# A change to a kernel

A Trainium2 kernel in raw Bass. Each change is traced through the code before it is run; then its result is given, and at the end why.

## The inputs

From the reference program:

~~~python
kernel_name = 'mk_adaln_ffn_d2_seqx_r2_a3fd0e'
~~~

The reference program's inputs, by name, type and shape:

~~~text
x: float32 [32, 128, 2048]
itok_B_3_7: int32 [32]
itok_B_0_7: int32 [32]
itok_B_2182_4065: int32 [32]
_lenS: int32 [32]
L0_cond_A: float32 [8, 2048, 16]
L0_cond_B: float32 [8, 16, 2048]
L0_ffn_up: float32 [16, 128, 512]
L0_ffn_down: float32 [16, 512, 128]
L0_ffn_perm: int32 [2048]
L1_cond_W_sess: float32 [8, 128, 256]
L1_cond_b_sess: float32 [8, 256]
L1_cond_W2: float32 [256, 128]
L1_cond_b2: float32 [128]
L1_ffn_qweight: int32 [2048, 1536]
L1_ffn_weight_scale: float32 [2048, 1]
L1_ffn_weight_zero_point: float32 [2048, 1]
L1_ffn_bias: float32 [2048]
~~~

## The kernel

This version passes the check below. Parts that the changes do not touch are left out, as marked.

~~~python
from contextlib import ExitStack
import numpy as np
import concourse.bass as bass
from concourse import mybir
F32 = mybir.dt.float32
F32R = mybir.dt.float32r
BF16 = mybir.dt.bfloat16
F16 = mybir.dt.float16
I32 = mybir.dt.int32
ALU = mybir.AluOpType
ACT = mybir.ActivationFunctionType
P = 128
B, C, D = 32, 128, 2048
NA, R = 8, 16
H, M = 16, 512
NS, HID = 8, 256
NK = D // P
GB = 4
GT = GB * C
NG = B // GB
HQ = 4
NQ = H // HQ
MT = M // P
KG = 7 * R
NIT = NQ * NG
STEPS = NIT * HQ
UNROLL = 8
LAST = STEPS // UNROLL
AHEAD = 2
KC = NK // HQ
CREDIT = 1
def earlier(i, k, lag):
    i2, k2 = i + (k - lag) // UNROLL, (k - lag) % UNROLL
    if isinstance(i, int) and not 0 <= i2 < LAST:
        return None
    return i2, k2
# ... lines 37 to 55 left out
def wait(engine, sem, count):
    if not (isinstance(count, int) and count <= 0):
        engine.wait_ge(sem, count)
def build(nc, xT, adown, bdown, up, down, w_sess, b_sess, w2, b2, qw, dense, perm, perm_row,
          adapter, session, chan_len, time_len, ident, expand, rows, out):
    with ExitStack() as top:
        def sem(name):
            return top.enter_context(nc.semaphore(name))
        def sb(ctx, name, shape, dt):
            return ctx.enter_context(nc.sbuf_tensor(name, shape, dt))
        g_dram = nc.dram_tensor("g_parts", [H, 3, R, NA, M], BF16).ap()
        bx_dram = nc.dram_tensor("bx_parts", [NG, P, GT], BF16).ap()
        ws_dram = nc.dram_tensor("ws_parts", [NS * C + 1, 2 * HID], F32).ap()
        y_dram = nc.dram_tensor("y_rows", [NIT, P, HQ, GT], F32).ap()
        x1_dram = nc.dram_tensor("x1_rows", [NG * D, GT], F32).ap()
        ident_sb = sb(top, "ident_sb", [P, P], F32)
        rows_sb = sb(top, "rows_sb", [P, 2], F32)
        perm_sb = sb(top, "perm_sb", [P, NK], I32)
        shift = sb(top, "shift", [P, NK], I32)
        ysum = sb(top, "ysum", [P, STEPS], F32)
        dense_sb = sb(top, "dense_sb", [P, 3, NK], F32)
        nzero = sb(top, "nzero", [P, NK], F32)
        ones = sb(top, "ones", [P, P], F32)
        ytot = sb(top, "ytot", [P, B], F32)
        st01 = ExitStack()
# ... lines 81 to 92 left out
        psum = top.enter_context(nc.psum_tensor("psum", [P, 8, 512], F32))
# ... lines 94 to 121 left out
        s_tot = sem("y_totals")
# ... lines 123 to 173 left out
        stq = ExitStack()
        qraw = [sb(stq, f"qraw{n}", [P, D], I32) for n in range(2)]
        stq.close()
        std.close()
        sb(stq, "under_qraw2", [P, (2 * HQ * MT * P - D)], F32)
        qraw.append(sb(stq, "qraw2", [P, D], I32))
        stq.close()
        st1.close()
        st01.close()
        U = [psum[:, 0:2, :], psum[:, 2:4, :]]
        DN, TX, YP, TY = (psum[:, b, :] for b in range(4, 8))
# ... lines 185 to 190 left out
        s_seen = sem("pool_waited")
# ... lines 192 to 212 left out
        st2 = ExitStack()
        q_sb = sb(st2, "q_sb", [P, NK, D], F32R)
        sum_sb = sb(st2, "sum_sb", [P, NG, GT], F32)
        yr = sb(st2, "yr", [P, 4, GT], F32)
        yh = sb(st2, "yh", [P, 4, GT], F32R)
        yl = sb(st2, "yl", [P, 4, GT], F32R)
        sdiag = sb(st2, "sdiag", [P, 2, GB, P], F32)
        dt_ = sb(st2, "dense_t", [P, 8, GT], F32)
        x1r = sb(st2, "x1r", [P, 4, GT], F32)
        st2.close()
        s_ph2 = sem("stage1_done")
        s_q = [sem(f"q_rows_loaded{n}") for n in range(3)]
        s_qb = sem("q_bits")
        s_qf = sem("q_ready")
        s_sd = sem("sum_diag")
        s_sm = sem("sum_product")
        s_se = sem("sum_copied")
        s_yld = [sem(f"y_loaded{n}") for n in range(4)]
        s_yh = sem("y_high")
        s_ysp = sem("y_split")
        s_yu = sem("y_used")
        s_x1l = [sem(f"x1_loaded{n}") for n in range(4)]
        s_acc = sem("dense_product")
        s_t = sem("zero_point_applied")
        s_du = sem("scale_applied")
        s_o = sem("out_ready")
        s_os = [sem(f"out_stored{n}") for n in range(8)]
        block = top.enter_context(nc.Block())
        SMALL = 16 * 13
        def wait_y_used(eng, g, half, k):
            hh = 2 * g + half
            if k >= 4:
                wait(eng, s_yu, hh * (NK - 1) + k - 3)
            elif not (isinstance(hh, int) and hh == 0):
                if k < 3:
                    eng.wait_ge(s_yu, (hh - 1) * (NK - 1) + k + NK - 3)
                else:
                    eng.wait_ge(s_acc, hh * 8)
        def store_first_bx(eng, g):
            for lo, part in ((0, 0), (32, 1), (64, 2), (96, 0)):
                eng.dma_start(bx_dram[g, lo:lo + 32, :], bxp[lo:lo + 32, part, :]).then_inc(s_bst, 16)
        def wait_stage1_stores(eng):
            eng.wait_ge(s_yst, 16 * (STEPS - UNROLL) + CREDIT)
            for n in range(2):
                eng.wait_ge(s_ytail[n], 16 * UNROLL // 2)
            for par in range(2):
                eng.wait_ge(s_x1st[par], 16 * HQ * NIT // 2)
        def enter_stage1(eng):
            eng.wait_ge(s_ph1, 4)
        @block.sync
        def _(sp):
# ... lines 264 to 305 left out
                def iteration(j, par):
                    it = NG * q + 2 * j + par
                    ahead = q == 0 and not (isinstance(j, int) and j == NG // 2 - 1)
                    if ahead:
                        for c in range(1 if isinstance(it, int) and it == 0 else 0, HQ):
                            load_chunk(it + AHEAD, c)
                    if not (isinstance(j, int) and it == NIT - 1):
                        last = isinstance(j, int) and j == NG // 2 - 1 and par == 1
                        load_bx((2 * j + par + 1) % NG, 1 - par, 2 * HQ * it, 0 if q or last else 64 * it)
# ... lines 315 to 336 left out
            def load_half(g, half):
                for k in range(NK):
                    n = k % 4
                    it = g + NG * (k // HQ)
                    it = it if isinstance(it, int) else sp.snap(it)
                    wait(sp, s_ysp, (2 * g + half) * NK + k - 3)
                    sp.dma_start(yr[:, n, :],
                                 y_dram[bass.ds(it, 1), :, k % HQ, :].rearrange("o p t -> (o p) t")).then_inc(s_yld[n], 16)
                    if 6 <= k < 14 and not (isinstance(g, int) and g == 0 and half == 0):
                        load_x1(g, half, k - 6)
            def load_x1(g, half, n):
                row = g * D + (half - 1) * 8 * P + n * P
                row = row if isinstance(row, int) else sp.snap(row)
                if n == 0 and isinstance(g, int):
                    sp.wait_ge(s_qf, NK)
                wait(sp, s_o, (2 * g + half - 1) * 8 + n - 3)
                sp.dma_start(x1r[:, n % 4, :], x1_dram[bass.ds(row, P), :]).then_inc(s_x1l[n % 4], 16)
            load_half(0, 0)
            load_half(0, 1)
            with sp.Fori(1, NG) as g:
                load_half(g, 0)
                load_half(g, 1)
            for n in range(8):
                load_x1(NG, 0, n)
            for n in range(8):
                sp.wait_ge(s_os[n], 16 * NG * 2)
        @block.gpsimd
        def _(pool):
            pool.wait_ge(s_perm, 16)
            for k in range(NK):
                nc.gpsimd.indirect_dma_start(
                    arow[:, k, :], None, adown[:],
                    bass.IndirectOffsetOnAxis(ap=perm_sb[:, k:k + 1], axis=0)).then_inc(s_apg, 16)
            pool.wait_ge(s_apg, 16 * NK)
            pool.wait_ge(s_tab, 1)
# ... lines 372 to 379 left out
            def gather_w(it, par, n):
                nc.gpsimd.tensor_copy(sw_idx[:, par, :], w_idx[:, bass.ds(it, 1), :].rearrange("p o h -> p (o h)")).then_inc(s_idx, 1)
                pool.wait_ge(s_idx, n)
                pool.sem_inc(s_seen, 1)
                for b in range(GB):
                    nc.gpsimd.indirect_dma_start(
                        ws[:, par, b, :, :].rearrange("p x h -> p (x h)").bitcast(F32), None, ws_dram[:],
                        bass.IndirectOffsetOnAxis(ap=sw_idx[:, par, b:b + 1], axis=0)).then_inc(s_wld[par], 16)
# ... lines 388 to 429 left out
            def iteration(it, par, quad, group):
# ... lines 431 to 436 left out
                if not (isinstance(it, int) and it >= NIT - 2):
                    pool.wait_ge(s_tx, HQ * (it + 1))
                    pool.wait_ge(s_x1st[par], 16 * HQ * ((it - par) // 2 + 1))
                    pool.sem_inc(s_seen, 1)
                    gather_x(it + 2, par, 2 * it + 4)
                if not (isinstance(it, int) and it == NIT - 1):
                    wait(pool, s_m1, HQ * it)
                    pool.sem_inc(s_seen, 1)
                    gather_w(it + 1, 1 - par, 2 * it + 5 if not (isinstance(it, int) and it >= NIT - 2) else 2 * NIT)
            def gather_q(k):
                nc.gpsimd.indirect_dma_start(
                    qraw[k % 3][:], None, qw[:],
                    bass.IndirectOffsetOnAxis(ap=perm_sb[:, k:k + 1], axis=0)).then_inc(s_q[k % 3], 16)
            for q in range(NQ):
                def pair(j):
                    for par in range(2):
                        it = NG * q + 2 * j + par
                        final = isinstance(j, int) and j == NG // 2 - 1
                        iteration(it, par, q if final and par == 1 else None,
                                  it + AHEAD if q == 0 and not final else None)
# ... lines 457 to 459 left out
                if q == NQ - 1:
                    pool.wait_ge(s_dld, H)
                    gather_q(0)
                    gather_q(1)
                pair(NG // 2 - 1)
            gather_q(2)
            pool.sem_inc(s_ph2, 1)
            pool.wait_ge(s_ph2, 4)
            for k in range(3, NK):
                pool.wait_ge(s_qf, k - 2)
                gather_q(k)
            with pool.Fori(0, 2 * NG) as hh:
                for n in range(8):
                    row = pool.snap(hh * 8 * P + n * P)
                    pool.wait_ge(s_o, hh * 8 + n + 1)
                    pool.sem_inc(s_seen, 1)
                    pool.dma_start(out[bass.ds(row, P), :], dt_[:, n, :]).then_inc(s_os[n], 16)
        @block.tensor
        def _(pe):
# ... lines 479 to 641 left out
            for g in range(NG):
                pe.wait_ge(s_sd, g + 2)
                nc.tensor.matmul(psum[:, g, :], ones[:], sdiag[:, g % 2, :, :].rearrange("p b t -> p (b t)"),
                                 start=True, stop=True).then_inc(s_sm, 1)
            def dense_group(g):
                for half in range(2):
                    for k in range(NK):
                        pe.wait_ge(s_qf, k + 1)
                        pe.wait_ge(s_ysp, g * 2 * NK + half * NK + k + 1)
                        for n in range(8):
                            if k == 0:
                                if half == 0 and isinstance(g, int):
                                    pe.wait_ge(s_se, n + 1)
                                else:
                                    pe.wait_ge(s_t, g * NK + half * 8 + n - 7)
                            col = (half * 8 + n) * P
                            nc.tensor.matmul(psum[:, n, :], q_sb[:, k, col:col + P], yh[:, k % 4, :],
                                             start=(k == 0), stop=False)
                            mm = nc.tensor.matmul(psum[:, n, :], q_sb[:, k, col:col + P], yl[:, k % 4, :],
                                                  start=False, stop=(k == NK - 1))
                            if k == NK - 1:
                                mm.then_inc(s_acc, 1)
                            elif n == 7:
                                mm.then_inc(s_yu, 1)
            dense_group(0)
            with pe.Fori(1, NG) as g:
                dense_group(g)
        @block.scalar
        def _(act):
            for dst, src in ((ad_i, adapter), (rows_sb, rows), (expand_sb, expand), (se_i, session),
                             (cl_i, chan_len), (tl_i, time_len), (ident_sb, ident), (b2_sb, b2)):
                act.dma_start(dst[:], src[:]).then_inc(s_small, 16)
            act.dma_start(pr_i[:], perm_row[:]).then_inc(s_small, 16)
            act.dma_start(bs_sb[:].rearrange("p a b -> p (a b)"), b_sess[:]).then_inc(s_small, 16)
            act.dma_start(dense_sb[:].rearrange("p a b -> p (a b)"), dense[:]).then_inc(s_small, 16)
            act.dma_start(w2raw[:].rearrange("p a b -> p (a b)"), w2[:]).then_inc(s_small, 16)
            act.dma_start(wraw[:], w_sess[:].rearrange("(s c) h -> c s h", c=C)).then_inc(s_small, 16)
# ... lines 679 to 787 left out
            def unpack(k):
                act.wait_ge(s_qb, k + 1)
                nc.scalar.activation(q_sb[:, k, :], qraw[k % 3][:], ACT.Copy).then_inc(s_qf, 1)
            def y_high(g, half, k):
                act.wait_ge(s_yld[k % 4], 16 * (8 * g + 4 * half + k // 4 + 1))
                wait_y_used(act, g, half, k)
                nc.scalar.activation(yh[:, k % 4, :], yr[:, k % 4, :], ACT.Copy).then_inc(s_yh, 1)
            def scale(g, half):
                for n in range(8):
                    nn = 8 * (1 - half) + n
                    act.wait_ge(s_t, (2 * g + half - 1) * 8 + n + 1)
                    nc.scalar.activation(dt_[:, n, :], dt_[:, n, :], ACT.Identity, bias=dense_sb[:, 2, nn:nn + 1],
                                         scale=dense_sb[:, 0, nn:nn + 1]).then_inc(s_du, 1)
            def half_group(g, half):
                for k in range(3):
                    y_high(g, half, k)
                scale(g, half)
                for k in range(3, NK):
                    y_high(g, half, k)
            unpack(0)
            unpack(1)
            for bank in range(NG):
                act.wait_ge(s_sm, bank + 1)
                nc.scalar.activation(sum_sb[:, bank, :], psum[:, bank, :], ACT.Copy).then_inc(s_se, 1)
            for k in range(NK):
                if 2 <= k + 1 < NK:
                    unpack(k + 1)
                y_high(0, 0, k)
            half_group(0, 1)
            with act.Fori(1, NG) as g:
                half_group(g, 0)
                half_group(g, 1)
            scale(NG, 0)
        @block.vector
        def _(dve):
            done = 0
            def own(instruction):
                nonlocal done
                done += 1
                instruction.then_inc(s_dv, 1)
# ... lines 828 to 830 left out
            def tables():
# ... lines 832 to 846 left out
                own(v.tensor_scalar(nzero[:], dense_sb[:, 1, :], -1.0, None, ALU.mult))
# ... lines 848 to 926 left out
            def low(par, slot, done_sem):
                v.tensor_tensor(al[:, par, slot, :, :], raw[:, slot, :, :],
                                ah[:, par, slot, :, :].bitcast(F32), ALU.subtract).then_inc(done_sem, 1)
            def bits(k):
                dve.wait_ge(s_q[k % 3], 16 * (k // 3 + 1))
                v.tensor_scalar(qraw[k % 3][:], qraw[k % 3][:], shift[:, k:k + 1], 63,
                                ALU.logical_shift_right, ALU.bitwise_and).then_inc(s_qb, 1)
            def step(i, k, group):
# ... lines 935 to 937 left out
                def mask():
                    v3 = UNROLL * ym_item[0] + ym_item[1]
                    dve.wait_ge(s_yb, v3 + 1)
                    wait(dve, s_ty, v3)
                    b = UNROLL * (ym_item[0] % (NG // 2)) + ym_item[1]
                    v.scalar_tensor_tensor(ym[:], permrow_f[:, bass.ds(ym_item[0] // (NG // 2) * HQ * P, HQ * P)],
                                           time_f[:, bass.ds(b, 1)], yb[:], ALU.is_lt, ALU.mult,
                                           accum_out=ysum[:, bass.ds(v3, 1)]).then_inc(s_ym, 1)
                def mixer_parts():
                    v2 = UNROLL * m2[0] + m2[1]
                    dve.wait_ge(s_gl1, v2 + 1)
                    wait(dve, s_m2, v2 + CREDIT)
                    v.tensor_copy(mh[:], raw[:, 2, :, :]).then_inc(s_gh1, 1)
                    dve.wait_ge(s_gh1, v2 + 1)
                    v.tensor_tensor(ml[:], raw[:, 2, :, :], mh[:].bitcast(F32), ALU.subtract).then_inc(s_gs1, 1)
# ... lines 953 to 957 left out
                else:
# ... lines 959 to 961 left out
                    if k >= 6:
                        bits(k - 6)
# ... lines 964 to 992 left out
            v.memset(ones[:], 1.0).then_inc(s_sd, 1)
            n_tot = 0
            ys = ysum[:].rearrange("p (q b) -> p q b", b=B)
            for a, b in ((ys[:, 0, :], ys[:, 1, :]), (ytot[:], ys[:, 2, :]), (ytot[:], ys[:, 3, :])):
                v.tensor_tensor(ytot[:], a, b, ALU.add).then_inc(s_tot, 1)
                n_tot += 1
                dve.wait_ge(s_tot, n_tot)
            dve.wait_ge(s_ph2, 4)
            for g in range(NG):
                wait(dve, s_sm, g - 1)
                for b in range(GB):
                    a = v.tensor_scalar(sdiag[:, g % 2, b, :], ident_sb[:], ytot[:, g * GB + b:g * GB + b + 1], None, ALU.mult)
                a.then_inc(s_sd, 1)
            bits(2)
            def y_low(g, half, k):
                dve.wait_ge(s_yh, (2 * g + half) * NK + k + 1)
                v.tensor_tensor(yl[:, k % 4, :], yr[:, k % 4, :], yh[:, k % 4, :].bitcast(F32),
                                ALU.subtract).then_inc(s_ysp, 1)
            def zero_point(g, half):
                last_g = g - 1 if half == 0 else g
                for n in range(8):
                    nn = 8 * (1 - half) + n
                    dve.wait_ge(s_acc, (2 * g + half - 1) * 8 + n + 1)
                    wait(dve, s_os[n], 16 * (2 * g + half - 1))
                    v.scalar_tensor_tensor(dt_[:, n, :], sum_sb[:, bass.ds(last_g, 1), :].rearrange("p o t -> p (o t)"),
                                           nzero[:, nn:nn + 1], psum[:, n, :], ALU.mult, ALU.add).then_inc(s_t, 1)
            def add_x1(g, half, n):
                e = (2 * g + half - 1) * 8 + n
                dve.wait_ge(s_du, e + 1)
                dve.wait_ge(s_x1l[n % 4], 16 * (2 * (2 * g + half - 1) + n // 4 + 1))
                v.tensor_tensor(dt_[:, n, :], dt_[:, n, :], x1r[:, n % 4, :], ALU.add).then_inc(s_o, 1)
            def half_group(g, half):
                for k in range(3):
                    y_low(g, half, k)
                zero_point(g, half)
                for k in range(3, NK):
                    y_low(g, half, k)
                    if 5 <= k < 13:
                        add_x1(g, half, k - 5)
            for k in range(NK):
                if 3 <= k + 2 < NK:
                    bits(k + 2)
                y_low(0, 0, k)
            half_group(0, 1)
            with dve.Fori(1, NG) as g:
                half_group(g, 0)
                half_group(g, 1)
            zero_point(NG, 0)
            for n in range(8):
                add_x1(NG, 0, n)
def kernel(x, itok_B_3_7, itok_B_0_7, itok_B_2182_4065, _lenS, L0_cond_A, L0_cond_B, L0_ffn_up, L0_ffn_down,
# ... lines 1044 to 1050 left out
    def columns(a):
        return np.asarray(a).reshape(NK, P).T
# ... lines 1053 to 1080 left out
    args = {name: nc.dram_tensor(name, a.shape, mybir.dt.from_np(a.dtype), kind="ExternalInput").ap()
            for name, a in arrays.items()}
    out = nc.dram_tensor("out", [NG * D, GT], F32, kind="ExternalOutput").ap()
# ... lines 1084 to 1087 left out
~~~

## The check

Each version is built for the chip and then run in the instruction-level simulator with its race detector on. The run must end, and the outputs must be finite and agree with the reference within bounds. A version can fail by a data race, a semaphore race, a deadlock, NaN or inf, wrong values, a read of memory that it has not written, or a refusal by the build. The simulator fills memory that was never written with NaN and refuses most reads of bytes that still belong to an earlier tile.

## Change 1, to the kernel above

~~~diff
--- before.py
+++ after.py
@@ -7,6 +7,7 @@
 BF16 = mybir.dt.bfloat16
 F16 = mybir.dt.float16
 I32 = mybir.dt.int32
+I8 = mybir.dt.int8
 ALU = mybir.AluOpType
 ACT = mybir.ActivationFunctionType
 P = 128
@@ -29,6 +30,20 @@
 AHEAD = 2
 KC = NK // HQ
 CREDIT = 1
+NP = NG // 2
+NB = 8
+HK = NK // 2
+HD = D // 2
+PRODUCTS = 7
+SLOTS = PRODUCTS * HK
+SUMS = ((1, 0, 1), (0,), (2, 3, 1), (3,), (0, 3, 0), (1, 3, 0), (0, 2, 0))
+QROWS = ((1, 1), (1, 0), (0, 0), (0, 1))
+QPLACE = (0, 6, 2, 5)
+QMADE = {1: (1, 6, 0, 0), 3: (3, 5, 2, 0), 4: (4, 2, 0, 0), 5: (5, 5, 0, 1), 6: (6, 6, 2, 1)}
+ACT_OUT = {0: 0, 1: 1, 3: 2}
+DVE_OUT = {2: 0, 4: 1, 5: 2, 6: 3}
+RAWS = 8
+QF = 4
 def earlier(i, k, lag):
     i2, k2 = i + (k - lag) // UNROLL, (k - lag) % UNROLL
     if isinstance(i, int) and not 0 <= i2 < LAST:
@@ -68,6 +83,8 @@
         ws_dram = nc.dram_tensor("ws_parts", [NS * C + 1, 2 * HID], F32).ap()
         y_dram = nc.dram_tensor("y_rows", [NIT, P, HQ, GT], F32).ap()
         x1_dram = nc.dram_tensor("x1_rows", [NG * D, GT], F32).ap()
+        tot_dram = nc.dram_tensor("y_tot", [B * P], F32).ap()
+        qhalf = qw.rearrange("k (h n) -> (k h) n", h=2)
         ident_sb = sb(top, "ident_sb", [P, P], F32)
         rows_sb = sb(top, "rows_sb", [P, 2], F32)
         perm_sb = sb(top, "perm_sb", [P, NK], I32)
@@ -75,8 +92,9 @@
         ysum = sb(top, "ysum", [P, STEPS], F32)
         dense_sb = sb(top, "dense_sb", [P, 3, NK], F32)
         nzero = sb(top, "nzero", [P, NK], F32)
-        ones = sb(top, "ones", [P, P], F32)
+        qidx = sb(top, "qidx", [P, 2, NK], I32)
         ytot = sb(top, "ytot", [P, B], F32)
+        yturn = sb(top, "yturn", [P, B], F32)
         st01 = ExitStack()
         x_idx = sb(st01, "x_idx", [P, NIT, HQ], I32)
         w_idx = sb(st01, "w_idx", [P, NIT, GB], I32)
@@ -172,12 +190,9 @@
         draw = sb(stc, "draw", [P, HQ, MT * P], F32)
         stc.close()
         stq = ExitStack()
-        qraw = [sb(stq, f"qraw{n}", [P, D], I32) for n in range(2)]
+        qraw = sb(stq, "qraw", [P, 3, HD], I32)
         stq.close()
         std.close()
-        sb(stq, "under_qraw2", [P, (2 * HQ * MT * P - D)], F32)
-        qraw.append(sb(stq, "qraw2", [P, D], I32))
-        stq.close()
         st1.close()
         st01.close()
         U = [psum[:, 0:2, :], psum[:, 2:4, :]]
@@ -211,43 +226,83 @@
         s_yst = sem("y_stored")
         s_ytail = [sem(f"y_tail_stored{n}") for n in range(2)]
         st2 = ExitStack()
-        q_sb = sb(st2, "q_sb", [P, NK, D], F32R)
-        sum_sb = sb(st2, "sum_sb", [P, NG, GT], F32)
-        yr = sb(st2, "yr", [P, 4, GT], F32)
+        qi = sb(st2, "qi", [P, PRODUCTS, HK, HD], I8)
+        qf = sb(st2, "qf", [P, QF, HD], F32R)
         yh = sb(st2, "yh", [P, 4, GT], F32R)
         yl = sb(st2, "yl", [P, 4, GT], F32R)
-        sdiag = sb(st2, "sdiag", [P, 2, GB, P], F32)
-        dt_ = sb(st2, "dense_t", [P, 8, GT], F32)
+        part = sb(st2, "part", [P, NB, GT], F32)
+        part2 = sb(st2, "part2", [P, NB, GT], F32)
+        dt_ = sb(st2, "dense_t", [P, NB, GT], F32)
+        sum_sb = sb(st2, "sum_sb", [P, NG, GT], F32)
         x1r = sb(st2, "x1r", [P, 4, GT], F32)
+        ob = sb(st2, "out_rows", [P, 4, GT], F32)
+        raw_a = sb(st2, "y_raw_a", [P, 6, GT], F32)
+        sb(st2, "over_qraw", [P, 3, HD], I32)
+        raw_b = sb(st2, "y_raw_b", [P, 2, GT], F32)
+        tb = sb(st2, "y_sum", [P, 2, GT], F32)
+        zt = sb(st2, "zero_part", [P, 2, GT], F32)
         st2.close()
+        y_raw = [raw_a[:, n, :] for n in range(6)] + [raw_b[:, n, :] for n in range(2)]
         s_ph2 = sem("stage1_done")
         s_q = [sem(f"q_rows_loaded{n}") for n in range(3)]
         s_qb = sem("q_bits")
+        s_qi = sem("q_placed")
+        s_qm = sem("q_operand_made")
         s_qf = sem("q_ready")
-        s_sd = sem("sum_diag")
-        s_sm = sem("sum_product")
-        s_se = sem("sum_copied")
-        s_yld = [sem(f"y_loaded{n}") for n in range(4)]
+        s_yst2 = sem("y_totals_stored")
+        s_sum = sem("y_totals_loaded")
+        s_raw = [sem(f"y_loaded{n}") for n in range(RAWS)]
+        s_tb = sem("y_summed")
         s_yh = sem("y_high")
         s_ysp = sem("y_split")
-        s_yu = sem("y_used")
+        s_yu = sem("slot_used")
+        s_acc = sem("bank_done")
+        s_eva = sem("bank_out_scalar")
+        s_evd = sem("bank_out_vector")
+        s_v = sem("parts_combined")
         s_x1l = [sem(f"x1_loaded{n}") for n in range(4)]
-        s_acc = sem("dense_product")
-        s_t = sem("zero_point_applied")
-        s_du = sem("scale_applied")
+        s_zt = sem("zero_part_made")
+        s_xz = sem("zero_part_added")
+        s_act_seen = sem("scalar_waited")
         s_o = sem("out_ready")
-        s_os = [sem(f"out_stored{n}") for n in range(8)]
+        s_os = [sem(f"out_stored{n}") for n in range(4)]
         block = top.enter_context(nc.Block())
         SMALL = 16 * 13
-        def wait_y_used(eng, g, half, k):
-            hh = 2 * g + half
-            if k >= 4:
-                wait(eng, s_yu, hh * (NK - 1) + k - 3)
-            elif not (isinstance(hh, int) and hh == 0):
-                if k < 3:
-                    eng.wait_ge(s_yu, (hh - 1) * (NK - 1) + k + NK - 3)
-                else:
-                    eng.wait_ge(s_acc, hh * 8)
+        def valid(x, first, last):
+            return not (first and x < 0) and not (last and x >= 0)
+        def final(pr, x, first, last):
+            if x < 0 and x >= -HK and not first:
+                return 32 * pr - 16 + x + HK, 0, 2 * pr - 2, x + HK
+            if 0 <= x < HK and not first:
+                return 32 * pr - 8 + x, 1, 2 * pr - 1, x
+            if last:
+                return None
+            if 24 <= x < 32:
+                return 32 * pr + x - 24, 1, 2 * pr, x - 24
+            if 32 <= x < 40:
+                return 32 * pr + x - 24, 0, 2 * pr + 1, x - 32
+            if 48 <= x < 56:
+                return 32 * pr + x - 32, 0, 2 * pr, x - 48
+            return None
+        def raw_number(x):
+            p, kk = divmod(x % SLOTS, HK)
+            first_raw = sum(min(len(SUMS[n]), 2) for n in range(p)) * HK
+            return first_raw + kk * min(len(SUMS[p]), 2) - (12 * HK if x < 0 else 0)
+        def raw_slot(n):
+            return next(x for x in range(-SLOTS, SLOTS) if raw_number(x) <= n < raw_number(x) + min(len(SUMS[x % SLOTS // HK]), 2))
+        def sum_number(x):
+            p, kk = divmod(x % SLOTS, HK)
+            return sum(len(SUMS[n]) > 2 for n in range(p)) * HK + kk - (5 * HK if x < 0 else 0)
+        def made_number(x):
+            p, kk = divmod(x, HK)
+            return sum(n in QMADE for n in range(p)) * HK + kk
+        def wait_slot_used(eng, pr, x):
+            p, kk = divmod(x % SLOTS, HK)
+            before = x // SLOTS
+            if kk < HK - 1:
+                eng.wait_ge(s_yu, (HK - 1) * PRODUCTS * (pr + before) + (HK - 1) * p + kk + 1)
+            else:
+                eng.wait_ge(s_acc, NB * PRODUCTS * (pr + before) + NB * (p + 1))
         def store_first_bx(eng, g):
             for lo, part in ((0, 0), (32, 1), (64, 2), (96, 0)):
                 eng.dma_start(bx_dram[g, lo:lo + 32, :], bxp[lo:lo + 32, part, :]).then_inc(s_bst, 16)
@@ -334,32 +389,45 @@
                 iteration(NG // 2 - 1, 1)
             sp.wait_ge(s_ph2, 4)
             wait_stage1_stores(sp)
-            def load_half(g, half):
-                for k in range(NK):
-                    n = k % 4
-                    it = g + NG * (k // HQ)
+            def load_raws(pr, x, first):
+                p, kk = divmod(x, HK)
+                for m, which in enumerate(SUMS[p][:2]):
+                    n = raw_number(x) + m
+                    k = kk + HK * (which % 2)
+                    it = 2 * pr + which // 2 + NG * (k // HQ)
                     it = it if isinstance(it, int) else sp.snap(it)
-                    wait(sp, s_ysp, (2 * g + half) * NK + k - 3)
-                    sp.dma_start(yr[:, n, :],
-                                 y_dram[bass.ds(it, 1), :, k % HQ, :].rearrange("o p t -> (o p) t")).then_inc(s_yld[n], 16)
-                    if 6 <= k < 14 and not (isinstance(g, int) and g == 0 and half == 0):
-                        load_x1(g, half, k - 6)
-            def load_x1(g, half, n):
-                row = g * D + (half - 1) * 8 * P + n * P
+                    if not (first and n < RAWS):
+                        sp.wait_ge(s_ysp, SLOTS * pr + raw_slot(n - RAWS) + 1)
+                    sp.dma_start(y_raw[n % RAWS],
+                                 y_dram[bass.ds(it, 1), :, k % HQ, :].rearrange("o p t -> (o p) t")).then_inc(s_raw[n % RAWS], 16)
+            def load_x1(event):
+                f, half, g, n = event
+                row = g * D + (NB * half + n) * P
                 row = row if isinstance(row, int) else sp.snap(row)
-                if n == 0 and isinstance(g, int):
-                    sp.wait_ge(s_qf, NK)
-                wait(sp, s_o, (2 * g + half - 1) * 8 + n - 3)
+                wait(sp, s_o, f - 3)
                 sp.dma_start(x1r[:, n % 4, :], x1_dram[bass.ds(row, P), :]).then_inc(s_x1l[n % 4], 16)
-            load_half(0, 0)
-            load_half(0, 1)
-            with sp.Fori(1, NG) as g:
-                load_half(g, 0)
-                load_half(g, 1)
-            for n in range(8):
-                load_x1(NG, 0, n)
-            for n in range(8):
-                sp.wait_ge(s_os[n], 16 * NG * 2)
+            def load_pair(pr, first=False):
+                for x in range(SLOTS):
+                    load_raws(pr, x, first)
+                    if first and x == 4:
+                        for n in range(4):
+                            sp.dma_start(tot_dram.rearrange("(b i t) -> i b t", i=4, t=B)[n, :, :],
+                                         yturn[n * B:(n + 1) * B, :]).then_inc(s_yst2, 16)
+                    if first and x == 10:
+                        sp.wait_ge(s_yst2, 64)
+                        sp.dma_start(sum_sb[:].rearrange("p g t -> p (g t)"),
+                                     tot_dram.rearrange("(o t) -> o t", o=1).broadcast_to([P, B * P])).then_inc(s_sum, 16)
+                    event = final(pr, x - 4, first, False)
+                    if event:
+                        load_x1(event)
+            sp.wait_ge(s_tot, 4)
+            load_pair(0, True)
+            with sp.Fori(1, NP) as pr:
+                load_pair(pr)
+            for x in range(-4, HK):
+                load_x1(final(NP, x, False, True))
+            for n in range(4):
+                sp.wait_ge(s_os[n], 16 * NG * NK // 4)
         @block.gpsimd
         def _(pool):
             pool.wait_ge(s_perm, 16)
@@ -443,10 +511,14 @@
                     wait(pool, s_m1, HQ * it)
                     pool.sem_inc(s_seen, 1)
                     gather_w(it + 1, 1 - par, 2 * it + 5 if not (isinstance(it, int) and it >= NIT - 2) else 2 * NIT)
-            def gather_q(k):
+            def gather_q(r):
+                p, kk = divmod(r, HK)
+                half, upper = QROWS[p]
+                if r >= 3:
+                    pool.wait_ge(s_qi, r - 2)
                 nc.gpsimd.indirect_dma_start(
-                    qraw[k % 3][:], None, qw[:],
-                    bass.IndirectOffsetOnAxis(ap=perm_sb[:, k:k + 1], axis=0)).then_inc(s_q[k % 3], 16)
+                    qraw[:, r % 3, :], None, qhalf[:],
+                    bass.IndirectOffsetOnAxis(ap=qidx[:, half, HK * upper + kk:HK * upper + kk + 1], axis=0)).then_inc(s_q[r % 3], 16)
             for q in range(NQ):
                 def pair(j):
                     for par in range(2):
@@ -459,21 +531,44 @@
                     pair(j)
                 if q == NQ - 1:
                     pool.wait_ge(s_dld, H)
-                    gather_q(0)
-                    gather_q(1)
+                    for r in range(3):
+                        gather_q(r)
                 pair(NG // 2 - 1)
-            gather_q(2)
             pool.sem_inc(s_ph2, 1)
             pool.wait_ge(s_ph2, 4)
-            for k in range(3, NK):
-                pool.wait_ge(s_qf, k - 2)
-                gather_q(k)
-            with pool.Fori(0, 2 * NG) as hh:
-                for n in range(8):
-                    row = pool.snap(hh * 8 * P + n * P)
-                    pool.wait_ge(s_o, hh * 8 + n + 1)
-                    pool.sem_inc(s_seen, 1)
-                    pool.dma_start(out[bass.ds(row, P), :], dt_[:, n, :]).then_inc(s_os[n], 16)
+            wait_stage1_stores(pool)
+            def place_q(r):
+                p, kk = divmod(r, HK)
+                pool.wait_ge(s_qb, r + 1)
+                nc.gpsimd.tensor_copy(qi[:, QPLACE[p], kk, :], qraw[:, r % 3, :]).then_inc(s_qi, 1)
+            def add_x1(event):
+                f, half, g, n = event
+                pool.wait_ge(s_zt, f + 1)
+                pool.wait_ge(s_x1l[n % 4], 16 * ((f - n % 4) // 4 + 1) if isinstance(f, int) else 4 * f - 4 * (n % 4) + 16)
+                nc.gpsimd.tensor_tensor(x1r[:, n % 4, :], x1r[:, n % 4, :], zt[:, n % 2, :], ALU.add).then_inc(s_xz, 1)
+            def store_out(event):
+                f, half, g, n = event
+                row = g * D + (NB * half + n) * P
+                row = row if isinstance(row, int) else pool.snap(row)
+                pool.wait_ge(s_o, f + 1)
+                pool.sem_inc(s_seen, 1)
+                pool.dma_start(out[bass.ds(row, P), :], ob[:, n % 4, :]).then_inc(s_os[n % 4], 16)
+            def pool_pair(pr, lo, hi, first=False, last=False):
+                for t in range(lo, hi):
+                    if first and 0 <= t + 4 < 4 * HK:
+                        place_q(t + 4)
+                        if t + 7 < 4 * HK:
+                            gather_q(t + 7)
+                    event = final(pr, t + 1, first, last)
+                    if event:
+                        add_x1(event)
+                    event = final(pr, t - 1, first, last)
+                    if event:
+                        store_out(event)
+            pool_pair(0, -4, SLOTS - 4, first=True)
+            with pool.Fori(1, NP) as pr:
+                pool_pair(pr, -4, SLOTS - 4)
+            pool_pair(NP, -4, HK + 1, last=True)
         @block.tensor
         def _(pe):
             pe.wait_ge(s_bld, 16)
@@ -639,33 +734,31 @@
             step_loop(pe, step, 8)
             pe.sem_inc(s_ph2, 1)
             pe.wait_ge(s_ph2, 4)
-            for g in range(NG):
-                pe.wait_ge(s_sd, g + 2)
-                nc.tensor.matmul(psum[:, g, :], ones[:], sdiag[:, g % 2, :, :].rearrange("p b t -> p (b t)"),
-                                 start=True, stop=True).then_inc(s_sm, 1)
-            def dense_group(g):
-                for half in range(2):
-                    for k in range(NK):
-                        pe.wait_ge(s_qf, k + 1)
-                        pe.wait_ge(s_ysp, g * 2 * NK + half * NK + k + 1)
-                        for n in range(8):
-                            if k == 0:
-                                if half == 0 and isinstance(g, int):
-                                    pe.wait_ge(s_se, n + 1)
+            def dense_pair(pr):
+                for p in range(PRODUCTS):
+                    for kk in range(HK):
+                        x = HK * p + kk
+                        pe.wait_ge(s_qf, SLOTS * pr + x + 1)
+                        pe.wait_ge(s_ysp, SLOTS * pr + x + 1)
+                        for n in range(NB):
+                            if kk == 0:
+                                q, of = (p - 1, pr) if p else (PRODUCTS - 1, pr - 1)
+                                if q in ACT_OUT:
+                                    wait(pe, s_eva, NB * (3 * of + ACT_OUT[q]) + n + 1)
                                 else:
-                                    pe.wait_ge(s_t, g * NK + half * 8 + n - 7)
-                            col = (half * 8 + n) * P
-                            nc.tensor.matmul(psum[:, n, :], q_sb[:, k, col:col + P], yh[:, k % 4, :],
-                                             start=(k == 0), stop=False)
-                            mm = nc.tensor.matmul(psum[:, n, :], q_sb[:, k, col:col + P], yl[:, k % 4, :],
-                                                  start=False, stop=(k == NK - 1))
-                            if k == NK - 1:
+                                    wait(pe, s_evd, NB * (4 * of + DVE_OUT[q]) + n + 1)
+                            first_mm = kk == 0 and p in (0, 2, 4, 6)
+                            nc.tensor.matmul(psum[:, n, :], qf[:, x % QF, n * P:(n + 1) * P],
+                                             yh[:, x % 4, :], start=first_mm, stop=False, skip_group_check=True)
+                            mm = nc.tensor.matmul(psum[:, n, :], qf[:, x % QF, n * P:(n + 1) * P], yl[:, x % 4, :],
+                                                  start=False, stop=kk == HK - 1, skip_group_check=True)
+                            if kk == HK - 1:
                                 mm.then_inc(s_acc, 1)
-                            elif n == 7:
+                            elif n == NB - 1:
                                 mm.then_inc(s_yu, 1)
-            dense_group(0)
-            with pe.Fori(1, NG) as g:
-                dense_group(g)
+            dense_pair(0)
+            with pe.Fori(1, NP) as pr:
+                dense_pair(pr)
         @block.scalar
         def _(act):
             for dst, src in ((ad_i, adapter), (rows_sb, rows), (expand_sb, expand), (se_i, session),
@@ -785,39 +878,68 @@
             act.sem_inc(s_ph2, 1)
             act.wait_ge(s_ph2, 4)
             wait_stage1_stores(act)
-            def unpack(k):
-                act.wait_ge(s_qb, k + 1)
-                nc.scalar.activation(q_sb[:, k, :], qraw[k % 3][:], ACT.Copy).then_inc(s_qf, 1)
-            def y_high(g, half, k):
-                act.wait_ge(s_yld[k % 4], 16 * (8 * g + 4 * half + k // 4 + 1))
-                wait_y_used(act, g, half, k)
-                nc.scalar.activation(yh[:, k % 4, :], yr[:, k % 4, :], ACT.Copy).then_inc(s_yh, 1)
-            def scale(g, half):
-                for n in range(8):
-                    nn = 8 * (1 - half) + n
-                    act.wait_ge(s_t, (2 * g + half - 1) * 8 + n + 1)
-                    nc.scalar.activation(dt_[:, n, :], dt_[:, n, :], ACT.Identity, bias=dense_sb[:, 2, nn:nn + 1],
-                                         scale=dense_sb[:, 0, nn:nn + 1]).then_inc(s_du, 1)
-            def half_group(g, half):
-                for k in range(3):
-                    y_high(g, half, k)
-                scale(g, half)
-                for k in range(3, NK):
-                    y_high(g, half, k)
-            unpack(0)
-            unpack(1)
-            for bank in range(NG):
-                act.wait_ge(s_sm, bank + 1)
-                nc.scalar.activation(sum_sb[:, bank, :], psum[:, bank, :], ACT.Copy).then_inc(s_se, 1)
-            for k in range(NK):
-                if 2 <= k + 1 < NK:
-                    unpack(k + 1)
-                y_high(0, 0, k)
-            half_group(0, 1)
-            with act.Fori(1, NG) as g:
-                half_group(g, 0)
-                half_group(g, 1)
-            scale(NG, 0)
+            def q_operand(pr, x, first):
+                p, kk = divmod(x % SLOTS, HK)
+                if not (first and x < QF):
+                    wait_slot_used(act, pr, x - QF)
+                if first:
+                    if p in QMADE:
+                        act.wait_ge(s_qm, made_number(x) + 1)
+                    else:
+                        act.wait_ge(s_qi, x + 1)
+                elif x < 0:
+                    act.wait_ge(s_qm, HK * len(QMADE))
+                nc.scalar.activation(qf[:, x % QF, :], qi[:, p, kk, :], ACT.Copy).then_inc(s_qf, 1)
+            def y_source(x):
+                p = x % SLOTS // HK
+                return tb[:, x % 2, :] if len(SUMS[p]) > 2 else y_raw[raw_number(x) % RAWS]
+            def y_high(pr, x, first):
+                p = x % SLOTS // HK
+                if not (first and x < 4):
+                    wait_slot_used(act, pr, x - 4)
+                if len(SUMS[p]) > 2:
+                    act.wait_ge(s_tb, 5 * HK * pr + sum_number(x) + 1)
+                else:
+                    n = raw_number(x)
+                    act.wait_ge(s_raw[n % RAWS], 16 * (12 * pr + n // RAWS + 1))
+                nc.scalar.activation(yh[:, x % 4, :], y_source(x), ACT.Copy).then_inc(s_yh, 1)
+            def bank_out(pr, p, first):
+                for n in range(NB):
+                    act.wait_ge(s_acc, NB * (PRODUCTS * pr + p) + n + 1)
+                    if p == 0:
+                        if not first:
+                            act.wait_ge(s_evd, NB * (4 * pr - 2) + n + 1)
+                        dst = part
+                    else:
+                        if not (first and p == 1):
+                            act.wait_ge(s_o, 32 * pr + n + 1 - (8 if p == 1 else 0))
+                        dst = dt_
+                    nc.scalar.activation(dst[:, n, :], psum[:, n, :], ACT.Copy).then_inc(s_eva, 1)
+            def zero_part(event, first):
+                f, half, g, n = event
+                act.wait_ge(s_sum, 16)
+                wait(act, s_xz, f - 1)
+                act.sem_inc(s_act_seen, 1)
+                nn = NB * half + n
+                nc.scalar.activation(zt[:, n % 2, :], sum_sb[:, bass.ds(g, 1), :].rearrange("p o t -> p (o t)"),
+                                     ACT.Identity, bias=dense_sb[:, 2, nn:nn + 1],
+                                     scale=nzero[:, nn:nn + 1]).then_inc(s_zt, 1)
+            def act_pair(pr, lo, hi, first=False, last=False):
+                for t in range(lo, hi):
+                    p, kk = divmod(t % SLOTS, HK)
+                    if kk == HK - 1 and p in ACT_OUT and valid(t, first, last):
+                        bank_out(pr, p, first)
+                    if valid(t + 3, first, last):
+                        q_operand(pr, t + 3, first)
+                    if valid(t + 3, first, last):
+                        y_high(pr, t + 3, first)
+                    event = final(pr, t + 1, first, last)
+                    if event:
+                        zero_part(event, first)
+            act_pair(0, -4, SLOTS - 4, first=True)
+            with act.Fori(1, NP) as pr:
+                act_pair(pr, -4, SLOTS - 4)
+            act_pair(NP, -4, HK, last=True)
         @block.vector
         def _(dve):
             done = 0
@@ -844,7 +966,9 @@
                 own(v.tensor_copy(wsp[:, :, 0, :], wraw[:]))
                 own(v.tensor_copy(time_f[:], tl_i[:]))
                 own(v.tensor_copy(permrow_f[:], pr_i[:]))
-                own(v.tensor_scalar(nzero[:], dense_sb[:, 1, :], -1.0, None, ALU.mult))
+                own(v.scalar_tensor_tensor(nzero[:], dense_sb[:, 1, :], -1.0, dense_sb[:, 0, :], ALU.mult, ALU.mult))
+                for h in range(2):
+                    own(v.tensor_scalar(qidx[:, h, :], perm_sb[:], 2.0, float(h), ALU.mult, ALU.add))
                 own(v.tensor_scalar(pmod[:], perm_sb[:], 3, None, ALU.bitwise_and))
                 own(v.memset(bias_v[:], 0.0))
                 for n in range(NS):
@@ -927,10 +1051,6 @@
             def low(par, slot, done_sem):
                 v.tensor_tensor(al[:, par, slot, :, :], raw[:, slot, :, :],
                                 ah[:, par, slot, :, :].bitcast(F32), ALU.subtract).then_inc(done_sem, 1)
-            def bits(k):
-                dve.wait_ge(s_q[k % 3], 16 * (k // 3 + 1))
-                v.tensor_scalar(qraw[k % 3][:], qraw[k % 3][:], shift[:, k:k + 1], 63,
-                                ALU.logical_shift_right, ALU.bitwise_and).then_inc(s_qb, 1)
             def step(i, k, group):
                 s = UNROLL * i + k
                 now, dn, tx = earlier(i, k, 0), earlier(i, k, 1), earlier(i, k, 2)
@@ -959,8 +1079,6 @@
                     if m2:
                         mixer_parts()
                     mask()
-                    if k >= 6:
-                        bits(k - 6)
                 if now:
                     dve.wait_ge(s_gl, 2 * s + 1)
                     wait(dve, s_dn, s - 1)
@@ -990,56 +1108,105 @@
             for watched, count in ((s_x1, STEPS), (s_ym, STEPS), (s_xl, STEPS), (s_gs1, STEPS)):
                 dve.wait_ge(watched, count)
             dve.sem_inc(s_ph2, 1)
-            v.memset(ones[:], 1.0).then_inc(s_sd, 1)
             n_tot = 0
             ys = ysum[:].rearrange("p (q b) -> p q b", b=B)
             for a, b in ((ys[:, 0, :], ys[:, 1, :]), (ytot[:], ys[:, 2, :]), (ytot[:], ys[:, 3, :])):
                 v.tensor_tensor(ytot[:], a, b, ALU.add).then_inc(s_tot, 1)
                 n_tot += 1
                 dve.wait_ge(s_tot, n_tot)
+            v.transpose(yturn[:], ytot[:]).then_inc(s_tot, 1)
             dve.wait_ge(s_ph2, 4)
-            for g in range(NG):
-                wait(dve, s_sm, g - 1)
-                for b in range(GB):
-                    a = v.tensor_scalar(sdiag[:, g % 2, b, :], ident_sb[:], ytot[:, g * GB + b:g * GB + b + 1], None, ALU.mult)
-                a.then_inc(s_sd, 1)
-            bits(2)
-            def y_low(g, half, k):
-                dve.wait_ge(s_yh, (2 * g + half) * NK + k + 1)
-                v.tensor_tensor(yl[:, k % 4, :], yr[:, k % 4, :], yh[:, k % 4, :].bitcast(F32),
-                                ALU.subtract).then_inc(s_ysp, 1)
-            def zero_point(g, half):
-                last_g = g - 1 if half == 0 else g
-                for n in range(8):
-                    nn = 8 * (1 - half) + n
-                    dve.wait_ge(s_acc, (2 * g + half - 1) * 8 + n + 1)
-                    wait(dve, s_os[n], 16 * (2 * g + half - 1))
-                    v.scalar_tensor_tensor(dt_[:, n, :], sum_sb[:, bass.ds(last_g, 1), :].rearrange("p o t -> p (o t)"),
-                                           nzero[:, nn:nn + 1], psum[:, n, :], ALU.mult, ALU.add).then_inc(s_t, 1)
-            def add_x1(g, half, n):
-                e = (2 * g + half - 1) * 8 + n
-                dve.wait_ge(s_du, e + 1)
-                dve.wait_ge(s_x1l[n % 4], 16 * (2 * (2 * g + half - 1) + n // 4 + 1))
-                v.tensor_tensor(dt_[:, n, :], dt_[:, n, :], x1r[:, n % 4, :], ALU.add).then_inc(s_o, 1)
-            def half_group(g, half):
-                for k in range(3):
-                    y_low(g, half, k)
-                zero_point(g, half)
-                for k in range(3, NK):
-                    y_low(g, half, k)
-                    if 5 <= k < 13:
-                        add_x1(g, half, k - 5)
-            for k in range(NK):
-                if 3 <= k + 2 < NK:
-                    bits(k + 2)
-                y_low(0, 0, k)
-            half_group(0, 1)
-            with dve.Fori(1, NG) as g:
-                half_group(g, 0)
-                half_group(g, 1)
-            zero_point(NG, 0)
-            for n in range(8):
-                add_x1(NG, 0, n)
+            wait_stage1_stores(dve)
+            def q_bits(r):
+                p, kk = divmod(r, HK)
+                k = HK * QROWS[p][1] + kk
+                dve.wait_ge(s_q[r % 3], 16 * (r // 3 + 1))
+                v.tensor_scalar(qraw[:, r % 3, :], qraw[:, r % 3, :], shift[:, k:k + 1], 63,
+                                ALU.logical_shift_right, ALU.bitwise_and).then_inc(s_qb, 1)
+            def q_make(x):
+                p, kk = divmod(x, HK)
+                to, a, b, minus = QMADE[p]
+                if p < 4:
+                    dve.wait_ge(s_qi, x + 1)
+                if made_number(x):
+                    dve.wait_ge(s_qm, made_number(x))
+                v.tensor_tensor(qi[:, to, kk, :], qi[:, a, kk, :], qi[:, b, kk, :],
+                                ALU.subtract if minus else ALU.add).then_inc(s_qm, 1)
+            def y_sum(pr, x, first):
+                if not (first and x < 2):
+                    dve.wait_ge(s_ysp, SLOTS * pr + x - 1)
+                p = x % SLOTS // HK
+                n = raw_number(x)
+                for m in (n, n + 1):
+                    dve.wait_ge(s_raw[m % RAWS], 16 * (12 * pr + m // RAWS + 1))
+                v.tensor_tensor(tb[:, x % 2, :], y_raw[n % RAWS], y_raw[(n + 1) % RAWS],
+                                ALU.subtract if SUMS[p][2] else ALU.add).then_inc(s_tb, 1)
+            def y_low(pr, x):
+                p = x % SLOTS // HK
+                dve.wait_ge(s_yh, SLOTS * pr + x + 1)
+                src = tb[:, x % 2, :] if len(SUMS[p]) > 2 else y_raw[raw_number(x) % RAWS]
+                v.tensor_tensor(yl[:, x % 4, :], src, yh[:, x % 4, :].bitcast(F32), ALU.subtract).then_inc(s_ysp, 1)
+            def bank_out(pr, p):
+                for n in range(NB):
+                    dve.wait_ge(s_acc, NB * (PRODUCTS * pr + p) + n + 1)
+                    if p == 2:
+                        dve.wait_ge(s_eva, NB * 3 * pr + n + 1)
+                        a = v.tensor_tensor(part[:, n, :], psum[:, n, :], part[:, n, :], ALU.add)
+                    elif p == 4:
+                        dve.wait_ge(s_v, 16 * pr + n + 1)
+                        a = v.tensor_tensor(part2[:, n, :], psum[:, n, :], part2[:, n, :], ALU.add)
+                    elif p == 5:
+                        dve.wait_ge(s_v, 16 * pr + NB + n + 1)
+                        dve.wait_ge(s_o, 32 * pr + NB + n + 1)
+                        a = v.tensor_tensor(dt_[:, n, :], psum[:, n, :], part[:, n, :], ALU.add)
+                    else:
+                        dve.wait_ge(s_evd, NB * (4 * pr + 1) + n + 1)
+                        dve.wait_ge(s_o, 32 * pr + 2 * NB + n + 1)
+                        a = v.tensor_tensor(dt_[:, n, :], psum[:, n, :], part2[:, n, :], ALU.add)
+                    a.then_inc(s_evd, 1)
+            def combine(pr, p, n):
+                dve.wait_ge(s_evd, NB * 4 * pr + n + 1)
+                dve.wait_ge(s_eva, NB * (3 * pr + (1 if p == 3 else 2)) + n + 1)
+                if p == 4:
+                    dve.wait_ge(s_v, 16 * pr + n + 1)
+                v.tensor_tensor(part2[:, n, :] if p == 3 else part[:, n, :], part[:, n, :], dt_[:, n, :],
+                                ALU.subtract).then_inc(s_v, 1)
+            def out_row(pr, x, event):
+                f, half, g, n = event
+                if 24 <= x < 40:
+                    dve.wait_ge(s_eva, NB * (3 * pr + (1 if x < 32 else 2)) + n + 1)
+                else:
+                    dve.wait_ge(s_evd, NB * (4 * pr + (2 if x >= 48 else -1 if x >= 0 else -2)) + n + 1)
+                dve.wait_ge(s_xz, f + 1)
+                wait(dve, s_os[n % 4], (f - n % 4) * 4)
+                nn = NB * half + n
+                v.scalar_tensor_tensor(ob[:, n % 4, :], dt_[:, n, :], dense_sb[:, 0, nn:nn + 1], x1r[:, n % 4, :],
+                                       ALU.mult, ALU.add).then_inc(s_o, 1)
+            def vector_pair(pr, lo, hi, first=False, last=False):
+                for t in range(lo, hi):
+                    p, kk = divmod(t % SLOTS, HK)
+                    ends = kk == HK - 1 and p in DVE_OUT and valid(t, first, last)
+                    if ends and p < PRODUCTS - 1:
+                        bank_out(pr, p)
+                    if p in (3, 4) and valid(t, first, last):
+                        combine(pr, p, kk)
+                    event = final(pr, t, first, last)
+                    if event:
+                        out_row(pr, t, event)
+                    if ends and p == PRODUCTS - 1:
+                        bank_out(pr - 1, p)
+                    if first and 0 <= t + 4 < 4 * HK:
+                        q_bits(t + 4)
+                    if first and (t + 4) // HK in QMADE:
+                        q_make(t + 4)
+                    if valid(t + 4, first, last) and len(SUMS[(t + 4) % SLOTS // HK]) > 2:
+                        y_sum(pr, t + 4, first)
+                    if valid(t + 3, first, last):
+                        y_low(pr, t + 3)
+            vector_pair(0, -4, SLOTS - 4, first=True)
+            with dve.Fori(1, NP) as pr:
+                vector_pair(pr, -4, SLOTS - 4)
+            vector_pair(NP, -4, HK, last=True)
 def kernel(x, itok_B_3_7, itok_B_0_7, itok_B_2182_4065, _lenS, L0_cond_A, L0_cond_B, L0_ffn_up, L0_ffn_down,
            L0_ffn_perm, L1_cond_W_sess, L1_cond_b_sess, L1_cond_W2, L1_cond_b2, L1_ffn_qweight,
            L1_ffn_weight_scale, L1_ffn_weight_zero_point, L1_ffn_bias):
~~~

### Trace

1. Hunks in order.
- Constants: I8, NP=4, NB=8, HK=8, HD=1024, SLOTS=56, SUMS, QROWS, QPLACE, QMADE, ACT_OUT, DVE_OUT.
- DRAM: `tot_dram`, view `qhalf`. Top SBUF: `ones` out, `qidx` and `yturn` in.
- `qraw` becomes one [P,3,HD] tile; the separate `qraw2` goes.
- st2 is laid out anew: `qi` int8, `qf`, `part`, `part2`, `dt_`, `ob`, raws, `tb`, `zt`. Semaphores are replaced.
- sync: raw loads, totals round trip, x1 loads.
- gpsimd: gathers, `place_q`, `add_x1`, `store_out`.
- tensor: seven products on banks 0-7. scalar: `q_operand`, `y_high`, `bank_out`, `zero_part`.
- vector: tables, `q_bits`, `q_make`, `y_sum`, `y_low`, `bank_out`, `combine`, `out_row`; in-step `bits` removed.

2. Is the algebra right? Write Ahk for output half h and k half k, and Y0..Y3 for (g0,k0), (g0,k1), (g1,k0), (g1,k1). QPLACE puts A11 at 0, A10 at 6, A00 at 2, A01 at 5. Products: P0=A11(Y1-Y0), P1=(A10+A11)Y0, P2=A00(Y2-Y3), P3=(A01+A00)Y3, P4=(A00+A11)(Y0+Y3), P5=(A01-A11)(Y1+Y3), P6=(A10-A00)(Y0+Y2). These are Strassen's seven. In-place writes of places 5 and 6 happen at p=5 and 6, after p=3 and p=1 used the originals.

3. PSUM contents. `first_mm` holds only for p 0,2,4,6, so the bank holds P0, P0+P1, P2, P2+P3, P4, P4+P5, P6. The Trainium skill says a matmul without the first flag adds where the bit is set, and engine reads leave bits alone. Row (half 1,g0)=P0+P1 comes from x=24..31; (0,g1)=P2+P3 from 32..39. `part`=P0+P2; `part2`=part-dt_=P2-P1; `part`=part-dt_=P0-P3. p=4 gives part2=P4+P2-P1; p=5 gives dt_=P4+P5+P0-P3, row (0,g0); p=6 gives P6+P4+P2-P1, row (1,g1). All four match `final`.

4. Bank reuse. PE at p, kk=0 waits for evacuation n of product p-1. For pr=0, p=0 the count is 8*(-4+3)+n+1, at most 0, so `wait` skips it. pr=1 waits `s_evd` for 24+n+1, index 3 of pair 0, which is p=6. Closed.

5. `dt_`, `part`, `part2` reuse. p=1 waits `s_o` 32pr-8+n+1, the previous last rows. p=3 waits 32pr+n+1; `combine(3,n)` sits before that `out_row` on the same FIFO engine, so its read is also finished. p=5 waits `s_v` 16pr+8+n+1 and `s_o` 32pr+8+n+1. p=6 waits 32pr+16+n+1. Scalar p=0 waits `s_evd` 8*(4pr-2)+n+1, the p=5 reader of `part`. Each count names the right reader.

6. Raw ring. Raws per pair are 16+8+16+8+16+16+16=96, which is 12 per slot of 8, matching `12 * pr`. Load n waits `s_ysp` for the slot using n-8. For x=0 in pair 1, n-8=-8 lies in slot -4, count 56-4+1=53. `y_low` of that slot follows `y_sum` or `y_high`. No two loads on one semaphore overlap a pending wait.

7. `tb`, `yh`, `yl`, `qf`. `y_sum(x)` waits `s_ysp` x-1, so slot x-2 is consumed. x=-1 in pair 1: `sum_number`=39-40=-1, count 40pr; indices -1%2=1 and -1%4=3 agree with slot 55. `wait_slot_used` for x=-1 takes kk=7: `s_acc` 56(pr-1)+56. For x=-2: 49(pr-1)+42+7=49pr, the last `s_yu`. `yl` writes follow `s_yh`, which carries the slot wait.

8. Can the streams deadlock? At t, vector needs raws for t+4; sync reaches them after x1 for t-1, whose wait asks only for rows four earlier. `out_row(t)` needs gpsimd's t-1 add, scalar's t-1 `zero_part`, and sync's x1 load at x=t+4. That load follows raws whose wait names slot t at latest, already low at vector step t-3. Scalar `bank_out` at 31 needs rows through x=31, whose inputs are made at t=30. No cycle.

9. q path. gpsimd at t=-4 places r=0, then gathers r=3 after `s_qi` 1. `q_bits(3)` at t=-1 waits `s_q[0]` 32. `q_make(8)` at t=4 waits `s_qi` 9, placed at gpsimd t=4. `s_qm` ends at 40, which scalar awaits at x=-1. Values 0..63, sums up to 126 and differences from -63 fit int8. `qidx`=2*perm+h matches `(k h)` rows.

10. x1 and stores. For f=8, slot 0: `s_x1l` 48, `s_os` 32, `s_xz` 9. `zt[n%2]` waits `s_xz` f-1. x1 load waits `s_o` f-3. Final `s_os` is 16*8*16/4=512, 32 stores per slot. Boundaries: gpsimd's t+1 ends at 52 and resumes at -3=53; t-1 ends at 50 and resumes at -5=51. Nothing is skipped or repeated.

11. Totals. The 32x32 block transpose gives yturn[32n+b,t']=ytot[32n+t',b]. The store writes tot[128b+32n+t'], and the broadcast reads (4g+b')*128+t. `s_tot` reaches 4; `s_yst2` 64 precedes the load. `nzero` is now minus zero times scale, matching the bias form. Correct.

12. Space. st2: 57344+16384+8192+8192+3*16384+16384+8192+8192+12288+12288+3*4096=208896. Visible top is 512+8+64+64+512+192+64+128+128+128=1800, giving 210696 against about 212,800 usable; padding is tens of bytes. `over_qraw` begins at 184320. The base of `qraw` is in left-out lines. The old layout is informative: if `qraw[0]` lay at 184320, the old `qraw2`, 8192 below, started at 176128, exactly where the old `dt_` began, and the old `qraw[1]` was exactly `x1r`. That fits the old `s_qf` wait in `load_x1`; it is evidence, not proof.

13. Stage boundary. Three gathers occupy 12288 bytes where two took 16384, after the same `s_dld` wait. gpsimd, vector, scalar and sync all call `wait_stage1_stores` after `s_ph2`.

14. Operand rules. Each vector add has at most one PSUM input; gpsimd touches SBUF only; `qf` and `yh` are written as F32R. Local `final` inside `pair` shadows the function only there, where it is not called. Left-out stage bodies might reuse a new name, and register use of the many `snap` calls cannot be checked; neither shows a fault.

15. Weighing. Every traced count closes. The riskiest access is `raw_a`/`raw_b` beside `qraw` while gathers still run, guarded by the reserved `over_qraw` tile. The forecast is a pass, with doubt on placement and unseen builder limits.

Verdict before the run: it passes the check (chance of passing: 79 in 100).

### Result

The version passed the check. It also gave the right result on a Trainium2 chip.

## Why change 1 passed

A near version read memory that it had not written, or went out of bounds:

~~~text
RuntimeError: Attempt to read data for sbuf tensor qraw (id: 70) accessed memory that's potentially conflicting with
  - y_raw_b (line 83, 
~~~

From that version to this one (the hunks that bear on the fault; 11 others are left out):

~~~diff
--- before.py
+++ after.py
@@ -44,8 +44,5 @@
 DVE_OUT = {2: 0, 4: 1, 5: 2, 6: 3}
 RAWS = 8
-QF = 3
-ST01 = 59284
-ST1 = 108608 + 4 * 2 * MT * P * 4
-ST2_PAD = (ST01 + ST1 - (57344 + 12288 + 16384 * 5 + 8192 * 2 + 12288)) // 4
+QF = 4
 def earlier(i, k, lag):
     i2, k2 = i + (k - lag) // UNROLL, (k - lag) % UNROLL
@@ -231,5 +228,5 @@
         st2 = ExitStack()
         qi = sb(st2, "qi", [P, PRODUCTS, HK, HD], I8)
-        qf = sb(st2, "qf", [P, 3, HD], F32R)
+        qf = sb(st2, "qf", [P, QF, HD], F32R)
         yh = sb(st2, "yh", [P, 4, GT], F32R)
         yl = sb(st2, "yl", [P, 4, GT], F32R)
@@ -241,5 +238,4 @@
         ob = sb(st2, "out_rows", [P, 4, GT], F32)
         raw_a = sb(st2, "y_raw_a", [P, 6, GT], F32)
-        sb(st2, "under_qraw", [P, ST2_PAD], F32)
         sb(st2, "over_qraw", [P, 3, HD], I32)
         raw_b = sb(st2, "y_raw_b", [P, 2, GT], F32)
~~~

The easiest place to break is the memory shared by two layouts. `qraw` is still gathered into, read and rewritten in stage 2, while `st2` tiles over the same address range are already in use. What protects it is `sb(st2, "over_qraw", [P, 3, HD], I32)`, unused bytes between `raw_a` and `raw_b`, provided they coincide with `qraw`.

Here everything up to and including `raw_a` adds up to 184320 bytes, so the hole is 184320 to 196608. The old layout fits that base: the old `qraw2` coincides with the first half of the old `dt_`, and the old `qraw[1]` with the old `x1r`.

The near version computed its place instead. `ST01 + ST1` is 59284 + 124992 = 184276, and `ST2_PAD` is 1013 words, so with no rounding its hole ended at 196564. If `qraw` sits at 184320, its last bytes lay in `raw_b`. The message says a read of `qraw` met `y_raw_b`, which is that upper edge. Likely the hand sum missed alignment between earlier tiles; the exact base is in left-out lines.

Making `QF` 4 adds 4096 bytes, which replaces the 4052-byte pad and moves the hole up to 184320. The rule that no other tile may write a tile's bytes between its own last write and its read comes from the message. The other edits between the versions were not run separately.

The trace in hindsight. The forecast was right. Step 12 decided it: it added the tiles to 184320, inferred the base of `qraw` from the old `qraw2`, `dt_` and `x1r`, and called that evidence rather than proof. Step 15 named the same access and the same guard. The base of `qraw` in step 12 and the stage 1 bodies and `snap` limits in step 14 rested on left-out lines. The pass settles, for this build and simulator, that the hole covers `qraw`, that the space suffices, and that the many `snap` calls build.

To carry over. When a live buffer of one stage is protected by a same-sized hole in the next stage's layout, add both layouts in bytes, alignment included, and compare both edges of the hole. A start a few dozen bytes off leaves one edge inside a neighbouring tile.
